# Split-precision query and key operands for the score matmuls, a shared SBUF region for raw weights and attention buffers, and a new step order on the tensor and vector engines

A Trainium2 kernel in raw Bass, reviewed for correctness before it was run.

## The reference

~~~python
import numpy as np
import jax
import jax.numpy as jnp
def _softmax(x, axis=-1):
    return jax.nn.softmax(x, axis=axis)
def _gelu(x):
    return jax.nn.gelu(x, approximate=True)
def _silu(x):
    return jax.nn.silu(x)
def _sigmoid(x):
    return jax.nn.sigmoid(x)
def _layernorm(x, axis=-1, eps=1e-05):
    m = jnp.mean(x, axis=axis, keepdims=True)
    v = jnp.var(x, axis=axis, keepdims=True)
    return (x - m) / jnp.sqrt(v + eps)
def _scatter_add(tgt, idx, src, axis=0):
    return tgt.at[idx].add(src)
def _segment_sum(src, seg, n):
    return jax.ops.segment_sum(src, seg, n)
kernel_name = 'mk_adj_preln_d1_adj_r2_c2107b'
def setup_inputs(seed: int=0):
    np.random.seed(seed)
    _w = jnp.asarray
    def _rec_inputs():
        import jax
        import jax.numpy as jnp
        _gk = jax.random.key(seed)
        x = -0.0001538 + 1 * jax.random.normal(jax.random.fold_in(_gk, 1), (128, 128, 384), jnp.float32)
        _a = jax.random.bernoulli(jax.random.fold_in(_gk, 2), 0.03125, (128, 128, 128))
        _a = jnp.logical_or(_a, jnp.eye(128, dtype=bool))
        adj = _a
        return (x, adj)
    x, adj = _rec_inputs()
    def _L0_gnn_setup():
        import jax, jax.numpy as jnp
        import numpy as np
        B, S, H = (4, 1024, 384)
        NUM_HEADS = 6
        HEAD_SIZE = H // NUM_HEADS
        NEG = -9000000000000000.0
        def _heads(x):
            b, s, _ = x.shape
            return x.reshape(b, s, NUM_HEADS, HEAD_SIZE).transpose(0, 2, 1, 3)
        key = jax.random.key(seed)
        ks = jax.random.split(key, 10)
        seq_inputs = jax.random.normal(ks[0], (B, S, H), dtype=jnp.float32)
        gm = jax.random.randint(ks[1], (B, S, S), 0, 2) > 0
        graph_mask = gm | jnp.eye(S, dtype=bool)[None]
        sc = 1.0 / np.sqrt(H)
        Wq = jax.random.normal(ks[2], (H, H), dtype=jnp.float32) * sc
        bq = jnp.zeros((H,), dtype=jnp.float32)
        Wk = jax.random.normal(ks[3], (H, H), dtype=jnp.float32) * sc
        bk = jnp.zeros((H,), dtype=jnp.float32)
        Wv = jax.random.normal(ks[4], (H, H), dtype=jnp.float32) * sc
        bv = jnp.zeros((H,), dtype=jnp.float32)
        Wf = jax.random.normal(ks[5], (H, H), dtype=jnp.float32) * sc
        bf = jnp.zeros((H,), dtype=jnp.float32)
        return {'seq_inputs': seq_inputs, 'Wq': Wq, 'bq': bq, 'Wk': Wk, 'bk': bk, 'Wv': Wv, 'bv': bv, 'Wf': Wf, 'bf': bf, 'graph_mask': graph_mask}
    _L0_gnn_all = _L0_gnn_setup()
    _L0_gnn_in = {k: v for k, v in _L0_gnn_all.items() if k in ('Wq', 'bq', 'Wk', 'bk', 'Wv', 'bv', 'Wf', 'bf')}
    del _L0_gnn_all
    return {'x': x, 'adj': adj, 'L0_gnn_Wq': _L0_gnn_in['Wq'], 'L0_gnn_bq': _L0_gnn_in['bq'], 'L0_gnn_Wk': _L0_gnn_in['Wk'], 'L0_gnn_bk': _L0_gnn_in['bk'], 'L0_gnn_Wv': _L0_gnn_in['Wv'], 'L0_gnn_bv': _L0_gnn_in['bv'], 'L0_gnn_Wf': _L0_gnn_in['Wf'], 'L0_gnn_bf': _L0_gnn_in['bf']}
def reference(x, adj, L0_gnn_Wq, L0_gnn_bq, L0_gnn_Wk, L0_gnn_bk, L0_gnn_Wv, L0_gnn_bv, L0_gnn_Wf, L0_gnn_bf):
    import jax
    import jax.numpy as jnp
    def _L0_gnn_ref(seq_inputs, Wq, bq, Wk, bk, Wv, bv, Wf, bf, graph_mask):
        import jax, jax.numpy as jnp
        import numpy as np
        B, S, H = (4, 1024, 384)
        NUM_HEADS = 6
        HEAD_SIZE = H // NUM_HEADS
        NEG = -9000000000000000.0
        def _heads(x):
            b, s, _ = x.shape
            return x.reshape(b, s, NUM_HEADS, HEAD_SIZE).transpose(0, 2, 1, 3)
        q = _heads(seq_inputs @ Wq + bq)
        k = _heads(seq_inputs @ Wk + bk)
        v = _heads(seq_inputs @ Wv + bv)
        scores = jnp.einsum('bhqd,bhkd->bhqk', q, k) / np.sqrt(HEAD_SIZE)
        bias = jnp.where(graph_mask, 0.0, NEG)[:, None]
        probs = jax.nn.softmax(scores + bias, axis=-1)
        ctx = jnp.einsum('bhqk,bhkd->bhqd', probs, v)
        ctx = ctx.transpose(0, 2, 1, 3).reshape(seq_inputs.shape[0], seq_inputs.shape[1], H)
        return ctx @ Wf + bf
    h = jnp.maximum(_layernorm(x, axis=-1), 0.0)
    x = x + _L0_gnn_ref(h, L0_gnn_Wq, L0_gnn_bq, L0_gnn_Wk, L0_gnn_bk, L0_gnn_Wv, L0_gnn_bv, L0_gnn_Wf, L0_gnn_bf, adj)
    return x
_drawn_inputs = setup_inputs
def setup_inputs(seed=0):
    import zlib
    import numpy as np
    out = dict(_drawn_inputs(seed))
    spreads = {'L0_gnn_bq': (0.0, 0.67),
     'L0_gnn_bk': (0.0, 0.8),
     'L0_gnn_bv': (0.0, 0.1),
     'L0_gnn_bf': (0.0, 0.1)}
    factors = {}
    for name, (base, spread) in spreads.items():
        noise = np.random.default_rng([zlib.crc32(name.encode()), seed]).standard_normal(out[name].shape)
        drawn = base * np.exp(spread * noise) if base else spread * noise
        out[name] = jnp.asarray(drawn.astype(out[name].dtype))
    for name, factor in factors.items():
        out[name] = (out[name] * factor).astype(out[name].dtype)
    return out
~~~

## The kernel before

This version passed the check below.

~~~python
from contextlib import ExitStack
import concourse.bass as bass
from concourse import mybir
F32 = mybir.dt.float32
F32R = mybir.dt.float32r
U8 = mybir.dt.uint8
ALU = mybir.AluOpType
ACT = mybir.ActivationFunctionType
P = 128
RING = 8
GROUP = 4
LEAD_M = 11
LEAD_N = 9
LEAD_H = 8
LEAD_V = 1
LEAD_X = 4
NORM_EPS = 1e-5
MASKED = 9000000000000000.0
def bass_preln_graph_attention(nc, x, adj, Wq, bq, Wk, bk, Wv, bv, Wf, bf, out):
    B, S, H = x.shape
    C = H // P
    D = 64
    NH = H // D
    HALF = NH // 2
    ROOT = 0.125
    O_RING = 4
    N_RING = 4
    TILES = 2 * C
    SHARE = [[0], [1, 2], [3, 4], [5]]
    assert S == P and H == C * P and C == 3 and D * NH == H and B % RING == 0
    START, FIRST = -LEAD_M, GROUP
    LOOPS = (B - LEAD_M - FIRST) // RING
    SPLIT_AT = (START + 4, START + 7, START + 8, START + 9)
    AFTER, END = FIRST + RING * LOOPS, B + 1
    with ExitStack() as ctx:
        def sb(name, shape, dt=F32):
            return ctx.enter_context(nc.sbuf_tensor(name, shape, dt))
        def psum(name, shape):
            return ctx.enter_context(nc.psum_tensor(name, shape, F32))
        def sem(name):
            return ctx.enter_context(nc.semaphore(name))
        w_raw = sb("w_raw", [P, 4, C, H])
        w_hi = sb("w_hi", [P, 4, C, H], F32R)
        w_lo = sb("w_lo", [P, 4, C, H], F32R)
        bias_qk = sb("bias_qk", [P, TILES])
        bv_rows = sb("bv_rows", [P, H])
        bf_rows = sb("bf_rows", [P, H])
        ident = sb("ident", [P, P])
        minus_half = sb("minus_half", [P, 1])
        table_probe = sb("table_probe", [P, 1])
        x_in = sb("x_in", [P, RING, H])
        x_bf = sb("x_bf", [P, RING, H])
        h_rows = sb("h_rows", [P, 2, H])
        hT_hi = sb("hT_hi", [P, C, RING, P], F32R)
        hT_lo = sb("hT_lo", [P, C, RING, P], F32R)
        qkT = sb("qkT", [P, TILES, 2, GROUP * P])
        v_rows = sb("v_rows", [P, RING, H])
        adj_in = sb("adj_in", [P, 2, GROUP, P], U8)
        mask = sb("mask", [P, 2, P])
        neg_scores = sb("neg_scores", [P, NH, P])
        neg_max = sb("neg_max", [P, NH])
        probs = sb("probs", [P, NH, P])
        row_sum = sb("row_sum", [P, NH])
        inv_sum = sb("inv_sum", [P, NH])
        probs_n = sb("probs_n", [P, NH, P])
        pT = sb("pT", [P, 2, NH, P])
        cT_hi = sb("cT_hi", [P, 2, C, P], F32R)
        cT_lo = sb("cT_lo", [P, 2, C, P], F32R)
        out_rows = sb("out_rows", [P, O_RING, H])
        bn = sb("bn", [P, N_RING, 6])
        mean_var = sb("mean_var", [P, N_RING, 2])
        var_eps = sb("var_eps", [P, N_RING, 1])
        rstd = sb("rstd", [P, N_RING, 1])
        shift = sb("shift", [P, N_RING, 1])
        ps_even = psum("ps_even", [P, 512])
        ps_odd = psum("ps_odd", [P, 512])
        ps_pT = psum("ps_pT", [P, 2, 512])
        ps_ctx = psum("ps_ctx", [P, 512])
        ps_hT = psum("ps_hT", [P, 512])
        ps_v = psum("ps_v", [P, 512])
        ps_qk = psum("ps_qk", [P, 512])
        w_loaded = [sem(f"w_loaded{i}") for i in range(4)]
        b_loaded = sem("b_loaded")
        x_loaded = [sem(f"x_loaded{i}") for i in range(RING)]
        adj_loaded = [sem(f"adj_loaded{i}") for i in range(2)]
        out_stored = [sem(f"out_stored{i}") for i in range(O_RING)]
        zeroed = sem("zeroed")
        consts_ready = sem("consts_ready")
        w_hi_ready = sem("w_hi_ready")
        w_lo_ready = sem("w_lo_ready")
        bn_done = sem("bn_done")
        moments = sem("moments")
        var_ready = sem("var_ready")
        rstd_done = sem("rstd_done")
        norm_ready = sem("norm_ready")
        h_ready = sem("h_ready")
        hT_ready = sem("hT_ready")
        hT_hi_ready = sem("hT_hi_ready")
        hT_split = sem("hT_split")
        qk_ready = sem("qk_ready")
        qk_drained = sem("qk_drained")
        v_ready = sem("v_ready")
        v_drained = sem("v_drained")
        x_bf_ready = sem("x_bf_ready")
        mask_ready = sem("mask_ready")
        scores_ready = sem("scores_ready")
        masked = sem("masked")
        exp_done = sem("exp_done")
        inv_ready = sem("inv_ready")
        probs_ready = sem("probs_ready")
        pT_ready = sem("pT_ready")
        pT_drained = sem("pT_drained")
        ctx_ready = sem("ctx_ready")
        cT_hi_ready = sem("cT_hi_ready")
        cT_split = sem("cT_split")
        proj_ready = sem("proj_ready")
        out_ready = sem("out_ready")
        pool_passed, dve_passed = sem("pool_passed"), sem("dve_passed")
        adj_rows = adj
        W_Q, W_K, W_V, W_F = range(4)
        w_dram = [w.rearrange("(c p) n -> p c n", p=P) for w in (Wq, Wk, Wv, Wf)]
        def count(it, s, per=1, plus=0):
            return it * (RING * per) + (s * per + plus)
        def lap(it, s, ring=RING):
            return it * (RING // ring) + (s // ring + 1)
        def wait(eng, semaphore, value):
            if not isinstance(value, int) or value > 0:
                eng.wait_ge(semaphore, value)
        def held(eng, value):
            return value if isinstance(value, int) else eng.snap(value)
        def inside(it, s):
            return not isinstance(it, int) or 0 <= s < B
        def run(eng, step):
            for s in range(START, FIRST):
                step(0, s)
            with eng.Fori(0, LOOPS) as it:
                for s in range(FIRST, FIRST + RING):
                    step(it, s)
            for s in range(AFTER, END):
                step(0, s)
        def group_tiles(it, s):
            g = s // GROUP + 1
            if isinstance(it, int) and not 0 <= g < B // GROUP:
                return []
            return [(t, it * (2 * TILES) + (g * TILES + t)) for t in SHARE[s % GROUP]]
        def hT_bank(it, s):
            return ps_ctx if isinstance(it, int) and s < LEAD_H and s % 2 else ps_hT
        def second_bank(it, s):
            return ps_odd if isinstance(it, int) and s < 0 else ps_v
        def out_bank(s):
            return (ps_v, ps_qk)[len(SHARE[s % GROUP]) - 1]
        def tiles_before(it, s, place):
            s -= 1
            while len(SHARE[s % GROUP]) <= place:
                s -= 1
            made = s // GROUP * TILES + TILES + SHARE[s % GROUP][place] + 1
            if isinstance(it, int):
                return min(made, B // GROUP * TILES)
            return it * (2 * TILES) + made
        block = ctx.enter_context(nc.Block())
        @block.sync
        def _(sp):
            LEAD = 13
            LEAD_ADJ = 2 * GROUP
            def at(it, s):
                return held(sp, count(it, s))
            def load_x(it, s):
                if inside(it, s):
                    here = at(it, s)
                    wait(sp, x_bf_ready, count(it, s, plus=1 - RING))
                    wait(sp, h_ready, count(it, s, plus=1 - RING))
                    sp.dma_start(x_in[:, s % RING, :], x[bass.ds(here, 1), :, :].rearrange("b p n -> (b p) n")).then_inc(x_loaded[s % RING], 16)
            def load_adj(it, s):
                if inside(it, s) and s % GROUP == 0:
                    here, made = at(it, s), held(sp, count(it, s, plus=-GROUP))
                    if not isinstance(it, int):
                        sp.wait_ge(adj_loaded[s // GROUP % 2], 16)
                    wait(sp, mask_ready, made)
                    sp.dma_start(adj_in[:, s // GROUP % 2, :, :], adj_rows[:, bass.ds(here, GROUP), :]).then_inc(adj_loaded[s // GROUP % 2], 16)
            def load_w(i):
                sp.dma_start(w_raw[:, i, :, :], w_dram[i]).then_inc(w_loaded[i], 16)
            def store(it, s):
                here = at(it, s)
                wait(sp, out_ready, count(it, s, plus=1))
                sp.dma_start(out[bass.ds(here, 1), :, :].rearrange("b p n -> (b p) n"), out_rows[:, s % O_RING, :]).then_inc(out_stored[s % O_RING], 16)
            for s in range(GROUP):
                load_x(0, s)
            load_w(W_Q)
            load_x(0, GROUP)
            load_x(0, GROUP + 1)
            load_w(W_K)
            with nc.allow_non_contiguous_dma("biases, a column for each chunk of features"):
                sp.dma_start(bias_qk[:, 0:C], bq.rearrange("(c p) -> p c", p=P)).then_inc(b_loaded, 16)
                sp.dma_start(bias_qk[:, C:TILES], bk.rearrange("(c p) -> p c", p=P)).then_inc(b_loaded, 16)
            load_w(W_V)
            sp.dma_start(bv_rows[:], bv.rearrange("(a n) -> a n", a=1).broadcast_to([P, H])).then_inc(b_loaded, 16)
            sp.dma_start(bf_rows[:], bf.rearrange("(a n) -> a n", a=1).broadcast_to([P, H])).then_inc(b_loaded, 16)
            for s in range(GROUP + 2, RING):
                load_x(0, s)
            load_w(W_F)
            for s in range(LEAD_ADJ):
                load_adj(0, s)
            for s in range(RING, LEAD):
                load_x(0, s)
            loops = (B - LEAD) // RING
            with sp.Fori(0, loops) as it:
                for s in range(RING):
                    store(it, s)
                    load_x(it, s + LEAD)
                    load_adj(it, s + LEAD_ADJ)
            for s in range(RING * loops, B):
                store(0, s)
                load_x(0, s + LEAD)
                load_adj(0, s + LEAD_ADJ)
            for i in range(O_RING):
                sp.wait_ge(out_stored[i], 16 * (B // O_RING))
        @block.gpsimd
        def _(pool):
            pool.memset(ident[:], 0.0).then_inc(zeroed, 1)
            pool.memset(minus_half[:], -0.5).then_inc(consts_ready, 1)
            pool.wait_ge(zeroed, 1)
            pool.affine_select(out=ident[:], in_=ident[:], compare_op=ALU.not_equal, fill=1.0, base=0,
                               pattern=[[-1, P]], channel_multiplier=1).then_inc(consts_ready, 1)
            pool.wait_ge(consts_ready, 2)
            def norm_factors(it, s):
                if not inside(it, s):
                    return
                r = s % N_RING
                wait(pool, h_ready, count(it, s, plus=1 - N_RING))
                wait(pool, var_ready, count(it, s, plus=1))
                pool.tensor_tensor(rstd[:, r, :], var_eps[:, r, :], minus_half[:], ALU.pow).then_inc(rstd_done, 1)
                wait(pool, rstd_done, count(it, s, plus=1))
                pool.sem_inc(pool_passed)
                pool.tensor_scalar(shift[:, r, :], mean_var[:, r, 0:1], rstd[:, r, :], -1.0, ALU.mult, ALU.mult).then_inc(norm_ready, 1)
            def make_mask(it, s):
                if not inside(it, s):
                    return
                wait(pool, masked, count(it, s - 2, NH, NH))
                wait(pool, adj_loaded[s // GROUP % 2], lap(it, s) * 16)
                pool.sem_inc(pool_passed)
                pool.tensor_scalar(mask[:, s % 2, :], adj_in[:, s // GROUP % 2, s % GROUP, :], -1.0,
                                   MASKED / ROOT, ALU.add, ALU.mult).then_inc(mask_ready, 1)
            def add_bf(it, s):
                if not inside(it, s):
                    return
                if isinstance(it, int) and s == 0:
                    pool.wait_ge(b_loaded, 64)
                wait(pool, out_ready, count(it, s, plus=1 - RING))
                wait(pool, x_loaded[s % RING], lap(it, s) * 16)
                pool.tensor_tensor(x_bf[:, s % RING, :], x_in[:, s % RING, :], bf_rows[:], ALU.add).then_inc(x_bf_ready, 1)
            def normalise(it, s):
                if not inside(it, s):
                    return
                wait(pool, pT_ready, count(it, s))
                wait(pool, inv_ready, count(it, s, plus=1))
                pool.sem_inc(pool_passed)
                for h in range(NH):
                    last = pool.tensor_scalar(probs_n[:, h, :], probs[:, h, :], inv_sum[:, h:h + 1], 1.0,
                                              ALU.mult, ALU.mult)
                last.then_inc(probs_ready, 1)
            def step(it, s):
                make_mask(it, s + 1)
                add_bf(it, s + LEAD_X)
                normalise(it, s)
                norm_factors(it, s + LEAD_M)
            run(pool, step)
        @block.scalar
        def _(act):
            act.wait_ge(consts_ready, 2)
            act.activation(table_probe[:], minus_half[:], ACT.Exp)
            def layer_norm(it, s):
                if not inside(it, s):
                    return
                wait(act, hT_ready, count(it, s, plus=-1))
                wait(act, x_loaded[s % RING], lap(it, s) * 16)
                wait(act, norm_ready, count(it, s, plus=1))
                act.activation(h_rows[:, s % 2, :], x_in[:, s % RING, :], ACT.Relu,
                               bias=shift[:, s % N_RING, :], scale=rstd[:, s % N_RING, :]).then_inc(h_ready, 1)
            def exps(it, s):
                if not inside(it, s):
                    return
                wait(act, probs_ready, count(it, s))
                for h in range(NH):
                    wait(act, masked, count(it, s, NH, h + 1))
                    last = act.activation(probs[:, h, :], neg_scores[:, h, :], ACT.Exp,
                                          bias=neg_max[:, h:h + 1], scale=-1.0, accum_out=row_sum[:, h:h + 1])
                last.then_inc(exp_done, 1)
            def hT_to_hi(it, s):
                if not inside(it, s):
                    return
                wait(act, hT_ready, count(it, s, plus=1))
                act.activation(hT_hi[:, :, s % RING, :], hT_bank(it, s)[:, 0:H].rearrange("p (c n) -> p c n", c=C),
                               ACT.Copy).then_inc(hT_hi_ready, 1)
            def drain_qk(it, s):
                for place, (t, number) in enumerate(group_tiles(it, s)):
                    if isinstance(it, int) and number == 0:
                        act.wait_ge(b_loaded, 64)
                    wait(act, qk_ready, number + 1)
                    act.activation(qkT[:, t, (s // GROUP + 1) % 2, :], (ps_qk, second_bank(it, s))[place][:, :], ACT.Identity,
                                   bias=bias_qk[:, t:t + 1]).then_inc(qk_drained, 1)
            def drain_pT(it, s):
                if not inside(it, s):
                    return
                wait(act, pT_ready, count(it, s, plus=1))
                act.activation(pT[:, s % 2, :, :].rearrange("p (b h) n -> p b (h n)", b=2), ps_pT[:, :, 0:HALF * P],
                               ACT.Copy).then_inc(pT_drained, 1)
            def step(it, s):
                exps(it, s)
                layer_norm(it, s + LEAD_N)
                drain_qk(it, s)
                hT_to_hi(it, s + LEAD_H)
                drain_pT(it, s)
                if isinstance(it, int) and s in SPLIT_AT:
                    i = SPLIT_AT.index(s)
                    act.wait_ge(w_loaded[i], 16)
                    act.activation(w_hi[:, i, :, :], w_raw[:, i, :, :], ACT.Copy).then_inc(w_hi_ready, 1)
            run(act, step)
        @block.tensor
        def _(pe):
            pe.wait_ge(consts_ready, 2)
            def three_passes(o, hi, lo, w_hi_part, w_lo_part, stationary_w=False):
                n = 0
                for c in range(C):
                    for a, w in ((hi, w_hi_part), (hi, w_lo_part), (lo, w_hi_part)):
                        lhsT, rhs = (w(c), a(c)) if stationary_w else (a(c), w(c))
                        last = pe.matmul(o, lhsT, rhs, start=(n == 0), stop=(n == 3 * C - 1))
                        n += 1
                return last
            def scores(it, s):
                if not inside(it, s):
                    return
                g = s // GROUP
                if s % GROUP == 0:
                    wait(pe, qk_drained, it * (2 * TILES) + (g + 1) * TILES)
                wait(pe, masked, count(it, s, NH))
                j = (s % GROUP) * P
                for h in range(NH):
                    rows = slice(D * (h % 2), D * (h % 2) + D)
                    bank = (ps_even, ps_odd)[h % 2]
                    last = pe.matmul(bank[:, (h // 2) * P:(h // 2 + 1) * P],
                                     qkT[rows, h // 2, g % 2, j:j + P], qkT[rows, C + h // 2, g % 2, j:j + P],
                                     start=True, stop=True)
                last.then_inc(scores_ready, 1)
            def context(it, s):
                if not inside(it, s):
                    return
                wait(pe, v_drained, count(it, s, plus=1))
                wait(pe, cT_split, count(it, s))
                wait(pe, pT_drained, count(it, s, plus=1))
                for h in range(NH):
                    o = D * (h % 2)
                    last = pe.matmul(ps_ctx[o:o + D, (h // 2) * P:(h // 2 + 1) * P],
                                     v_rows[:, s % RING, h * D:(h + 1) * D], pT[:, s % 2, h, :],
                                     start=True, stop=True)
                last.then_inc(ctx_ready, 1)
            def transpose_h(it, s):
                if not inside(it, s):
                    return
                wait(pe, hT_split, count(it, s - (isinstance(it, int) and s < LEAD_H)))
                wait(pe, h_ready, count(it, s, plus=1))
                for c in range(C):
                    last = pe.transpose(hT_bank(it, s)[:, c * P:(c + 1) * P], h_rows[:, s % 2, c * P:(c + 1) * P], ident[:])
                last.then_inc(hT_ready, 1)
            def project_v(it, s):
                if not inside(it, s):
                    return
                step_s = s - LEAD_V
                if isinstance(it, int) and s == 0:
                    pe.wait_ge(w_lo_ready, W_V + 1)
                wait(pe, v_drained, count(it, s))
                wait(pe, out_ready, count(it, step_s - 1))
                if not isinstance(it, int) or step_s > 1:
                    wait(pe, qk_drained, tiles_before(it, step_s, 1))
                wait(pe, hT_split, count(it, s, plus=1))
                r = s % RING
                three_passes(ps_v[:, 0:H], lambda c: hT_hi[:, c, r, :], lambda c: hT_lo[:, c, r, :],
                             lambda c: w_hi[:, W_V, c, :], lambda c: w_lo[:, W_V, c, :]).then_inc(v_ready, 1)
            def project_qk(it, s):
                g = s // GROUP + 1
                slots = slice(g % 2 * GROUP, g % 2 * GROUP + GROUP)
                for place, (t, number) in enumerate(group_tiles(it, s)):
                    if t == 0:
                        wait(pe, hT_split, count(it, g * GROUP, plus=GROUP))
                    if place and second_bank(it, s) is ps_v:
                        wait(pe, v_drained, count(it, s + LEAD_V, plus=1))
                    elif place:
                        wait(pe, qk_drained, tiles_before(it, s, 1))
                    else:
                        wait(pe, qk_drained, tiles_before(it, s, 0))
                    i, m = (W_Q, W_K)[t // C], t % C
                    if isinstance(it, int) and g == 0:
                        pe.wait_ge(w_lo_ready, i + 1)
                    cols = slice(m * P, (m + 1) * P)
                    three_passes((ps_qk, second_bank(it, s))[place][:, :],
                                 lambda c: hT_hi[:, c, slots, :], lambda c: hT_lo[:, c, slots, :],
                                 lambda c: w_hi[:, i, c, cols], lambda c: w_lo[:, i, c, cols],
                                 stationary_w=True).then_inc(qk_ready, 1)
            def project_out(it, s):
                if not inside(it, s):
                    return
                if isinstance(it, int) and s == 0:
                    pe.wait_ge(w_lo_ready, W_F + 1)
                tiles = group_tiles(it, s + 1)
                if len(tiles) == 2:
                    wait(pe, qk_drained, tiles[0][1] + 1)
                elif inside(it, s + 1 + LEAD_V):
                    wait(pe, v_drained, count(it, s + 1 + LEAD_V, plus=1))
                wait(pe, out_ready, count(it, s))
                wait(pe, cT_split, count(it, s, plus=1))
                r = s % 2
                three_passes(out_bank(s + 1)[:, 0:H], lambda c: cT_hi[:, r, c, :], lambda c: cT_lo[:, r, c, :],
                             lambda c: w_hi[:, W_F, c, :], lambda c: w_lo[:, W_F, c, :]).then_inc(proj_ready, 1)
            def transpose_probs(it, s):
                if not inside(it, s):
                    return
                wait(pe, pT_drained, count(it, s))
                wait(pe, probs_ready, count(it, s, plus=1))
                for h in range(NH):
                    c = (h % HALF) * P
                    last = pe.transpose(ps_pT[:, h // HALF, c:c + P], probs_n[:, h, :], ident[:])
                last.then_inc(pT_ready, 1)
            def step(it, s):
                project_v(it, s + LEAD_V)
                context(it, s - 1)
                project_qk(it, s)
                filled = len(group_tiles(it, s)) > 0
                if not filled:
                    scores(it, s + 1)
                project_out(it, s - 1)
                transpose_h(it, s + LEAD_H)
                if filled:
                    scores(it, s + 1)
                transpose_probs(it, s)
            run(pe, step)
        @block.vector
        def _(dve):
            def row_moments(it, s):
                if not inside(it, s):
                    return
                r = s % N_RING
                wait(dve, norm_ready, count(it, s, plus=1 - N_RING))
                wait(dve, x_loaded[s % RING], lap(it, s) * 16)
                dve.bn_stats(bn[:, r, :], x_in[:, s % RING, :]).then_inc(bn_done, 1)
                wait(dve, bn_done, count(it, s, plus=1))
                dve.sem_inc(dve_passed)
                dve.bn_aggr(mean_var[:, r, :], bn[:, r, :]).then_inc(moments, 1)
                wait(dve, moments, count(it, s, plus=1))
                dve.tensor_scalar(var_eps[:, r, :], mean_var[:, r, 1:2], NORM_EPS, None, ALU.add).then_inc(var_ready, 1)
            def mask_and_max(it, s):
                if not inside(it, s):
                    return
                wait(dve, mask_ready, count(it, s, plus=1))
                wait(dve, scores_ready, count(it, s, plus=1))
                dve.sem_inc(dve_passed)
                for h in range(NH):
                    bank = (ps_even, ps_odd)[h % 2]
                    dve.tensor_tensor_reduce(neg_scores[:, h, :], bank[:, (h // 2) * P:(h // 2 + 1) * P],
                                             mask[:, s % 2, :], -ROOT, 3.0e38, ALU.add, ALU.min,
                                             neg_max[:, h:h + 1]).then_inc(masked, 1)
            def split_context(it, s):
                if not inside(it, s):
                    return
                r = s % 2
                wait(dve, ctx_ready, count(it, s, plus=1))
                dve.tensor_copy(cT_hi[:, r, :, :].rearrange("p c n -> p (c n)"), ps_ctx[:, 0:H]).then_inc(cT_hi_ready, 1)
                wait(dve, cT_hi_ready, count(it, s, plus=1))
                dve.tensor_tensor(cT_lo[:, r, :, :].rearrange("p c n -> p (c n)"), ps_ctx[:, 0:H],
                                  cT_hi[:, r, :, :].bitcast(F32).rearrange("p c n -> p (c n)"),
                                  ALU.subtract).then_inc(cT_split, 1)
            def invert_sums(it, s):
                if not inside(it, s):
                    return
                wait(dve, exp_done, count(it, s, plus=1))
                dve.reciprocal(inv_sum[:], row_sum[:]).then_inc(inv_ready, 1)
            def hT_to_lo(it, s):
                if not inside(it, s):
                    return
                wait(dve, hT_hi_ready, count(it, s, plus=1))
                dve.tensor_tensor(hT_lo[:, :, s % RING, :], hT_bank(it, s)[:, 0:H].rearrange("p (c n) -> p c n", c=C),
                                  hT_hi[:, :, s % RING, :].bitcast(F32), ALU.subtract).then_inc(hT_split, 1)
            def drain_v(it, s):
                if not inside(it, s):
                    return
                if isinstance(it, int) and s == 0:
                    dve.wait_ge(b_loaded, 64)
                wait(dve, v_ready, count(it, s, plus=1))
                dve.tensor_tensor(v_rows[:, s % RING, :], ps_v[:, 0:H], bv_rows[:], ALU.add).then_inc(v_drained, 1)
            def residual(it, s):
                if not inside(it, s):
                    return
                wait(dve, x_bf_ready, count(it, s, plus=1))
                wait(dve, out_stored[s % O_RING], (lap(it, s, O_RING) - 1) * 16)
                wait(dve, proj_ready, count(it, s, plus=1))
                dve.tensor_tensor(out_rows[:, s % O_RING, :], out_bank(s + 1)[:, 0:H], x_bf[:, s % RING, :],
                                  ALU.add).then_inc(out_ready, 1)
            def step(it, s):
                drain_v(it, s + LEAD_V)
                split_context(it, s - 1)
                invert_sums(it, s)
                residual(it, s - 1)
                hT_to_lo(it, s + LEAD_H)
                row_moments(it, s + LEAD_M)
                mask_and_max(it, s + 1)
                if isinstance(it, int) and s in SPLIT_AT:
                    i = SPLIT_AT.index(s)
                    dve.wait_ge(w_hi_ready, i + 1)
                    dve.tensor_tensor(w_lo[:, i, :, :], w_raw[:, i, :, :], w_hi[:, i, :, :].bitcast(F32),
                                      ALU.subtract).then_inc(w_lo_ready, 1)
            run(dve, step)
_INS = ["x", "adj", "L0_gnn_Wq", "L0_gnn_bq", "L0_gnn_Wk", "L0_gnn_bk", "L0_gnn_Wv", "L0_gnn_bv", "L0_gnn_Wf", "L0_gnn_bf"]
def kernel(**inputs):
    import numpy as _np
    import concourse.bacc as _bacc
    from concourse import mybir as _mybir
    from concourse.bass_utils import run_bass_kernel_spmd as _run
    nc = _bacc.Bacc("TRN2", target_bir_lowering=False, num_devices=1)
    arrays, args = {}, []
    for name in _INS:
        a = _np.asarray(inputs[name])
        if name == "adj":
            a = a.transpose(1, 0, 2)
        a = _np.ascontiguousarray(a)
        arrays[f"in_{name}_dram"] = a
        args.append(nc.dram_tensor(f"in_{name}_dram", a.shape, _mybir.dt.from_np(a.dtype), kind="ExternalInput").ap())
    shape = inputs["x"].shape
    args.append(nc.dram_tensor("out_0_dram", shape, _mybir.dt.from_np(_np.dtype("float32")), kind="ExternalOutput").ap())
    bass_preln_graph_attention(nc, *args)
    r = _run(nc, [arrays], core_ids=[0])
    return r.results[0]["out_0_dram"]
~~~

## The change

The score matmuls move from plain fp32 on 64 feature rows to three float32r passes on all 128 rows. Each drained query or key tile is kept as a high part from the scalar engine and a low part from the vector engine. Keys sit in a block layout with zeroed halves, so one 256-column matmul serves two heads. To make room, `w_raw` shares its memory with the value rows, scores, probabilities and transposed probabilities, and the value ring shrinks to four. The tensor and vector steps are reordered to fit the new work.

~~~diff
--- before.py
+++ after.py
@@ -23,11 +23,13 @@
     NH = H // D
     HALF = NH // 2
     ROOT = 0.125
     O_RING = 4
+    V_RING = 4
     N_RING = 4
     TILES = 2 * C
     SHARE = [[0], [1, 2], [3, 4], [5]]
+    TILE = [(0, 0), (0, 1), (1, 0), (0, 2), (1, 1), (1, 2)]
     assert S == P and H == C * P and C == 3 and D * NH == H and B % RING == 0
     START, FIRST = -LEAD_M, GROUP
     LOOPS = (B - LEAD_M - FIRST) // RING
     SPLIT_AT = (START + 4, START + 7, START + 8, START + 9)
@@ -38,9 +40,8 @@
         def psum(name, shape):
             return ctx.enter_context(nc.psum_tensor(name, shape, F32))
         def sem(name):
             return ctx.enter_context(nc.semaphore(name))
-        w_raw = sb("w_raw", [P, 4, C, H])
         w_hi = sb("w_hi", [P, 4, C, H], F32R)
         w_lo = sb("w_lo", [P, 4, C, H], F32R)
         bias_qk = sb("bias_qk", [P, TILES])
         bv_rows = sb("bv_rows", [P, H])
@@ -52,29 +53,32 @@
         x_bf = sb("x_bf", [P, RING, H])
         h_rows = sb("h_rows", [P, 2, H])
         hT_hi = sb("hT_hi", [P, C, RING, P], F32R)
         hT_lo = sb("hT_lo", [P, C, RING, P], F32R)
-        qkT = sb("qkT", [P, TILES, 2, GROUP * P])
-        v_rows = sb("v_rows", [P, RING, H])
+        HI, LO = range(2)
+        q_parts = sb("q_parts", [P, 2, C, 2, GROUP * P], F32R)
+        k_parts = sb("k_parts", [P, 2, 2, C, GROUP, 2, P], F32R)
         adj_in = sb("adj_in", [P, 2, GROUP, P], U8)
         mask = sb("mask", [P, 2, P])
-        neg_scores = sb("neg_scores", [P, NH, P])
         neg_max = sb("neg_max", [P, NH])
-        probs = sb("probs", [P, NH, P])
         row_sum = sb("row_sum", [P, NH])
         inv_sum = sb("inv_sum", [P, NH])
-        probs_n = sb("probs_n", [P, NH, P])
-        pT = sb("pT", [P, 2, NH, P])
+        pieces = (V_RING * H, NH * P, NH * P, NH * P, 2 * NH * P)
+        shared = sb("shared", [P, sum(pieces)])
+        w_raw = shared[:, 0:4 * C * H].rearrange("p (w c n) -> p w c n", w=4, c=C)
+        views = [shared[:, sum(pieces[:i]):sum(pieces[:i + 1])] for i in range(5)]
+        v_rows = views[0].rearrange("p (r n) -> p r n", r=V_RING)
+        neg_scores, probs, probs_n = [v.rearrange("p (h n) -> p h n", h=NH) for v in views[1:4]]
+        pT = views[4].rearrange("p (r h n) -> p r h n", r=2, h=NH)
         cT_hi = sb("cT_hi", [P, 2, C, P], F32R)
         cT_lo = sb("cT_lo", [P, 2, C, P], F32R)
         out_rows = sb("out_rows", [P, O_RING, H])
         bn = sb("bn", [P, N_RING, 6])
         mean_var = sb("mean_var", [P, N_RING, 2])
         var_eps = sb("var_eps", [P, N_RING, 1])
         rstd = sb("rstd", [P, N_RING, 1])
         shift = sb("shift", [P, N_RING, 1])
-        ps_even = psum("ps_even", [P, 512])
-        ps_odd = psum("ps_odd", [P, 512])
+        ps_sc = [psum(f"ps_sc{i}", [P, 512]) for i in range(2)]
         ps_pT = psum("ps_pT", [P, 2, 512])
         ps_ctx = psum("ps_ctx", [P, 512])
         ps_hT = psum("ps_hT", [P, 512])
         ps_v = psum("ps_v", [P, 512])
@@ -97,9 +101,11 @@
         hT_ready = sem("hT_ready")
         hT_hi_ready = sem("hT_hi_ready")
         hT_split = sem("hT_split")
         qk_ready = sem("qk_ready")
+        qk_hi_ready = sem("qk_hi_ready")
         qk_drained = sem("qk_drained")
+        k_zeroed = sem("k_zeroed")
         v_ready = sem("v_ready")
         v_drained = sem("v_drained")
         x_bf_ready = sem("x_bf_ready")
         mask_ready = sem("mask_ready")
@@ -145,9 +151,25 @@
             return [(t, it * (2 * TILES) + (g * TILES + t)) for t in SHARE[s % GROUP]]
         def hT_bank(it, s):
             return ps_ctx if isinstance(it, int) and s < LEAD_H and s % 2 else ps_hT
         def second_bank(it, s):
-            return ps_odd if isinstance(it, int) and s < 0 else ps_v
+            return ps_sc[1] if isinstance(it, int) and s < 0 else ps_v
+        def k_rows(e):
+            return slice(e * D, e * D + D)
+        def k_zeros(group, e):
+            return k_parts[k_rows(e), group % 2, :, :, :, 1 - e, :].rearrange("p a c j n -> p (a c j) n")
+        def zero_k(eng, group, e):
+            to = k_zeros(group, e)
+            eng.tensor_scalar(to, ident[k_rows(e), None, :].broadcast_to([D, to.shape[1], P]), 0.0, None,
+                              ALU.mult).then_inc(k_zeroed, 1)
+        def tile_parts(it, s, t, part):
+            kind, c = TILE[t]
+            par = (s // GROUP + 1) % 2
+            if kind == 0:
+                return [(slice(0, P), q_parts[:, part, c, par, :].rearrange("p (j n) -> p j n", j=GROUP))]
+            return [(k_rows(e), k_parts[k_rows(e), par, part, c, :, e, :]) for e in range(2)]
+        def head_scores(h):
+            return ps_sc[h // 4][:, h % 4 * P:h % 4 * P + P]
         def out_bank(s):
             return (ps_v, ps_qk)[len(SHARE[s % GROUP]) - 1]
         def tiles_before(it, s, place):
             s -= 1
@@ -262,13 +284,19 @@
                 make_mask(it, s + 1)
                 add_bf(it, s + LEAD_X)
                 normalise(it, s)
                 norm_factors(it, s + LEAD_M)
+                if isinstance(it, int) and s == SPLIT_AT[-1]:
+                    for e in range(2):
+                        zero_k(pool, 1, e)
+                        pool.wait_ge(k_zeroed, 3 + e)
             run(pool, step)
         @block.scalar
         def _(act):
             act.wait_ge(consts_ready, 2)
             act.activation(table_probe[:], minus_half[:], ACT.Exp)
+            to = k_zeros(0, 1)
+            act.activation(to, ident[k_rows(1), None, :].broadcast_to([D, to.shape[1], P]), ACT.Copy, scale=0.0).then_inc(k_zeroed, 1)
             def layer_norm(it, s):
                 if not inside(it, s):
                     return
                 wait(act, hT_ready, count(it, s, plus=-1))
@@ -295,10 +323,13 @@
                 for place, (t, number) in enumerate(group_tiles(it, s)):
                     if isinstance(it, int) and number == 0:
                         act.wait_ge(b_loaded, 64)
                     wait(act, qk_ready, number + 1)
-                    act.activation(qkT[:, t, (s // GROUP + 1) % 2, :], (ps_qk, second_bank(it, s))[place][:, :], ACT.Identity,
-                                   bias=bias_qk[:, t:t + 1]).then_inc(qk_drained, 1)
+                    kind, c = TILE[t]
+                    for rows, to in tile_parts(it, s, t, HI):
+                        last = act.activation(to, (ps_qk, second_bank(it, s))[place][rows, :].rearrange("p (j n) -> p j n", j=GROUP),
+                                              ACT.Identity, bias=bias_qk[rows, kind * C + c:kind * C + c + 1])
+                    last.then_inc(qk_hi_ready, 1)
             def drain_pT(it, s):
                 if not inside(it, s):
                     return
                 wait(act, pT_ready, count(it, s, plus=1))
@@ -330,17 +361,18 @@
                 if not inside(it, s):
                     return
                 g = s // GROUP
                 if s % GROUP == 0:
+                    if isinstance(it, int) and g < 2:
+                        pe.wait_ge(k_zeroed, 2 * g + 2)
                     wait(pe, qk_drained, it * (2 * TILES) + (g + 1) * TILES)
                 wait(pe, masked, count(it, s, NH))
                 j = (s % GROUP) * P
-                for h in range(NH):
-                    rows = slice(D * (h % 2), D * (h % 2) + D)
-                    bank = (ps_even, ps_odd)[h % 2]
-                    last = pe.matmul(bank[:, (h // 2) * P:(h // 2 + 1) * P],
-                                     qkT[rows, h // 2, g % 2, j:j + P], qkT[rows, C + h // 2, g % 2, j:j + P],
-                                     start=True, stop=True)
+                for c in range(C):
+                    o = ps_sc[c // 2][:, c % 2 * 2 * P:(c % 2 + 1) * 2 * P]
+                    for n, (a, b) in enumerate(((HI, HI), (HI, LO), (LO, HI))):
+                        last = pe.matmul(o, q_parts[:, a, c, g % 2, j:j + P], k_parts[:, g % 2, b, c, s % GROUP, :, :],
+                                         start=(n == 0), stop=(n == 2))
                 last.then_inc(scores_ready, 1)
             def context(it, s):
                 if not inside(it, s):
                     return
@@ -349,9 +381,9 @@
                 wait(pe, pT_drained, count(it, s, plus=1))
                 for h in range(NH):
                     o = D * (h % 2)
                     last = pe.matmul(ps_ctx[o:o + D, (h // 2) * P:(h // 2 + 1) * P],
-                                     v_rows[:, s % RING, h * D:(h + 1) * D], pT[:, s % 2, h, :],
+                                     v_rows[:, s % V_RING, h * D:(h + 1) * D], pT[:, s % 2, h, :],
                                      start=True, stop=True)
                 last.then_inc(ctx_ready, 1)
             def transpose_h(it, s):
                 if not inside(it, s):
@@ -386,9 +418,9 @@
                     elif place:
                         wait(pe, qk_drained, tiles_before(it, s, 1))
                     else:
                         wait(pe, qk_drained, tiles_before(it, s, 0))
-                    i, m = (W_Q, W_K)[t // C], t % C
+                    i, m = (W_Q, W_K)[TILE[t][0]], TILE[t][1]
                     if isinstance(it, int) and g == 0:
                         pe.wait_ge(w_lo_ready, i + 1)
                     cols = slice(m * P, (m + 1) * P)
                     three_passes((ps_qk, second_bank(it, s))[place][:, :],
@@ -425,16 +457,18 @@
                 project_qk(it, s)
                 filled = len(group_tiles(it, s)) > 0
                 if not filled:
                     scores(it, s + 1)
+                transpose_h(it, s + LEAD_H)
                 project_out(it, s - 1)
-                transpose_h(it, s + LEAD_H)
+                transpose_probs(it, s)
                 if filled:
                     scores(it, s + 1)
-                transpose_probs(it, s)
             run(pe, step)
         @block.vector
         def _(dve):
+            dve.wait_ge(consts_ready, 2)
+            zero_k(dve, 0, 0)
             def row_moments(it, s):
                 if not inside(it, s):
                     return
                 r = s % N_RING
@@ -452,10 +486,9 @@
                 wait(dve, mask_ready, count(it, s, plus=1))
                 wait(dve, scores_ready, count(it, s, plus=1))
                 dve.sem_inc(dve_passed)
                 for h in range(NH):
-                    bank = (ps_even, ps_odd)[h % 2]
-                    dve.tensor_tensor_reduce(neg_scores[:, h, :], bank[:, (h // 2) * P:(h // 2 + 1) * P],
+                    dve.tensor_tensor_reduce(neg_scores[:, h, :], head_scores(h),
                                              mask[:, s % 2, :], -ROOT, 3.0e38, ALU.add, ALU.min,
                                              neg_max[:, h:h + 1]).then_inc(masked, 1)
             def split_context(it, s):
                 if not inside(it, s):
@@ -477,15 +510,24 @@
                     return
                 wait(dve, hT_hi_ready, count(it, s, plus=1))
                 dve.tensor_tensor(hT_lo[:, :, s % RING, :], hT_bank(it, s)[:, 0:H].rearrange("p (c n) -> p c n", c=C),
                                   hT_hi[:, :, s % RING, :].bitcast(F32), ALU.subtract).then_inc(hT_split, 1)
+            def qk_to_lo(it, s):
+                for place, (t, number) in enumerate(group_tiles(it, s)):
+                    wait(dve, qk_hi_ready, number + 1)
+                    kind, c = TILE[t]
+                    for (rows, to), (_, hi) in zip(tile_parts(it, s, t, LO), tile_parts(it, s, t, HI)):
+                        last = dve.scalar_tensor_tensor(to, (ps_qk, second_bank(it, s))[place][rows, :].rearrange("p (j n) -> p j n", j=GROUP),
+                                                        bias_qk[rows, kind * C + c:kind * C + c + 1], hi.bitcast(F32),
+                                                        ALU.add, ALU.subtract)
+                    last.then_inc(qk_drained, 1)
             def drain_v(it, s):
                 if not inside(it, s):
                     return
                 if isinstance(it, int) and s == 0:
                     dve.wait_ge(b_loaded, 64)
                 wait(dve, v_ready, count(it, s, plus=1))
-                dve.tensor_tensor(v_rows[:, s % RING, :], ps_v[:, 0:H], bv_rows[:], ALU.add).then_inc(v_drained, 1)
+                dve.tensor_tensor(v_rows[:, s % V_RING, :], ps_v[:, 0:H], bv_rows[:], ALU.add).then_inc(v_drained, 1)
             def residual(it, s):
                 if not inside(it, s):
                     return
                 wait(dve, x_bf_ready, count(it, s, plus=1))
@@ -496,11 +538,12 @@
             def step(it, s):
                 drain_v(it, s + LEAD_V)
                 split_context(it, s - 1)
                 invert_sums(it, s)
-                residual(it, s - 1)
+                qk_to_lo(it, s)
                 hT_to_lo(it, s + LEAD_H)
                 row_moments(it, s + LEAD_M)
+                residual(it, s - 1)
                 mask_and_max(it, s + 1)
                 if isinstance(it, int) and s in SPLIT_AT:
                     i = SPLIT_AT.index(s)
                     dve.wait_ge(w_hi_ready, i + 1)
~~~

## The check

The check is the build for the chip, then a run in the instruction-level simulator with its race detector on. The run must end, and the outputs must be finite and agree with the reference within bounds. The ways it can end:

A. it passes
B. a data race: two accesses to the same memory (SBUF, PSUM or DRAM) that nothing orders, a PSUM bank conflict among them
C. a semaphore race: a wait that different increments can meet, or an increment or clear that is not ordered with a wait and can change what the wait sees
D. deadlock or hang: instructions wait on each other for ever, whether the build finds the cycle, the simulator stops, or the run times out
E. NaN or inf turns up in an output or on the way
F. wrong values: finite, but they differ from the reference by more than the check allows
G. a read of memory that was never written or still holds another tile's data, or an access out of bounds
H. the build refuses the kernel: no space, an operand or instruction that the hardware rules do not allow, or a check of the builder such as low-precision accumulation
I. the chip stops the program with an error

## The review, before the run

**Space.** The new tiles add 24576 B per partition: `q_parts` 24576, `k_parts` 49152 and `shared` 21504 replace 70656 B. The total is about 202.7 kB. The Trainium skill's SBUF page gives about 208 KiB (212992 B) usable, so it fits. PSUM still uses eight banks.

**`shared` aliasing.** `w_raw` covers columns 0–4607. The new occupants are:
- `v_rows` 0–1535
- `neg_scores` to 2303
- `probs` to 3071
- `probs_n` to 3839
- `pT` from 3840

The last raw reads are for i=3 at step -2. DVE does `wait_ge(w_hi_ready, i + 1)`, so ACT's four reads precede every later DVE write. The first overwrite is `drain_v(0)` at step -1. `exps(0)` waits on `masked`, `normalise(0)` on `inv_ready`, and `drain_pT(0)` follows `exps(0)`. All of these trail DVE's `w_lo` subtractions. Safe.

**Value ring of 4.** `drain_v(s+1)` overwrites v(s-3). It waits for `v_ready`, which PE raises two steps after `context(s-3)`. Safe.

**Key zeros.** `k_zeros(group, e)` merges (2,3,4) at a uniform stride of 256 into 24 blocks and covers both HI and LO. Data goes to slot e and zeros to slot 1-e of the same rows, so they are disjoint. Parity 0 is zeroed by ACT and DVE, parity 1 by Pool. PE waits for 2 at g=0 and 4 at g=1. Both waits fall in the prologue, at steps -1 and 3.

**`k_zeroed` has three incrementers.** A wait for 2 would be ambiguous if Pool could count early. Pool's first increment comes after `norm_factors(9)`, which waits `var_ready` ≥ 10 from DVE and `h_ready` ≥ 6 from ACT. Both come after those engines' own zeroing. The first two counts are therefore always ACT and DVE. Pool's waits for 3 and 4 cannot stall.

**Drain chain.** PE raises `qk_ready`, ACT writes HI and raises `qk_hi_ready`, and DVE writes LO and raises `qk_drained`. There is one increment per tile, placed on the last of the one or two instructions. The first PE reuse of `ps_qk`, `ps_v` or `ps_sc[1]` after a query or key tile comes behind a wait on `qk_drained`, which now follows both bank readers. ACT and DVE never read one bank together for the same tile. In a two-tile step, `project_out` enters `ps_qk` only after `tiles[0][1] + 1`.

**Tile order.** The first K tile (t=2) is now at step -3 and needs `w_lo_ready` ≥ 2. DVE provides it at the end of step -4, whose needs PE meets within step -4.

**Parity reuse.** Group g+1 overwrites the parity of group g-1. Its `qk_ready` follows that group's last `scores` in PE order.

**Deadlock.** In step s:
- `qk_to_lo(s)` needs only `project_qk(s)` and ACT.
- `hT_to_lo(s+8)` needs `transpose_h(s+8)`, now before `project_out`.
- `residual(s-1)` needs `project_out(s-1)`, whose tile and `cT_split` waits are met earlier in DVE's step.
- `transpose_probs(s)` needs `invert_sums(s)`, also earlier.

`residual` now follows `row_moments(s+11)`. That x load is issued after `store(s-2)`, which needs only the residual of DVE step s-1. No cycle. The tail with no tiles (s ≥ 124) keeps its order.

**Banks and flags.** Chunks 0 and 1 share `ps_sc[0]`. Chunk 1's `start` clears bits, not data, and chunk 0's three passes are already finished. This matches the accumulation rule on the Trainium skill's PSUM page. `head_scores(h)` maps h to bank h//4, column (h%4)·128, in agreement with chunk h//2 and slot h%2.

**Numerics.** LO is (psum + bias) − HI with the same bias column. Dropping lo·lo is negligible.

**Least trust.** The least certain place is `zero_k` on Pool: a float32r output, a stride-0 source, and no `sem_inc(pool_passed)` between the wait and the second call. Close behind is the three-engine `k_zeroed`. Nothing shown forbids either.

A 71%, B 6%, C 6%, D 4%, E 1%, F 3%, G 2%, H 6%, I 1%

Forecast: A

## The result

The version passed the check.

## An earlier try

An earlier version of this change failed with a data race:

~~~text
RaceCondition: Serialization hazard (Pool instruction with Q7 core 0 reading SBUF partitions 64-79 then Pool instruction with Q7 core 4 reading SBUF partitions 64-79): the earlier instruction is Pool instruction #9 and engine Pool is only synchronized with Pool instructions through #8 when the current instruction issues; two Q7 cores both reading, or both writing, the same 16 SBUF partitions at the same time can corrupt data and hang the Pool engine (seen on trn2 hardware). Make the Pool engine wait for the earlier instruction's completion before it issues the current one.
Earlier instruction:
I-306 :  PL TensorScalarPtr wait:S[consts_ready]>=2 out=[dt.float32r@k_parts_set+786432:[[12288, 64], [256, 24], [1, 128]]] in=[dt.float32@ident_set+8192:[[128, 64], [0, 24], [1, 128]], 0] op0=AluOpType.mult reverse0=False op1=AluOpType.bypass reverse1=False apply_transpose=False is_tensor_scalar_addr=False is_scalar_tensor_tensor=False is_tensor_tensor_scan=False negate_second_output=False  update:S[k_zeroed]++1
Current instruction:
[cut]
~~~

From that version to this one:

~~~diff
--- before.py
+++ after.py
@@ -244,8 +244,6 @@
             pool.affine_select(out=ident[:], in_=ident[:], compare_op=ALU.not_equal, fill=1.0, base=0,
                                pattern=[[-1, P]], channel_multiplier=1).then_inc(consts_ready, 1)
             pool.wait_ge(consts_ready, 2)
-            zero_k(pool, 0, 1)
-            pool.wait_ge(consts_ready, 2)
             def norm_factors(it, s):
                 if not inside(it, s):
                     return
@@ -290,11 +288,14 @@
                 if isinstance(it, int) and s == SPLIT_AT[-1]:
                     for e in range(2):
                         zero_k(pool, 1, e)
+                        pool.wait_ge(k_zeroed, 3 + e)
             run(pool, step)
         @block.scalar
         def _(act):
             act.wait_ge(consts_ready, 2)
             act.activation(table_probe[:], minus_half[:], ACT.Exp)
+            to = k_zeros(0, 1)
+            act.activation(to, ident[k_rows(1), None, :].broadcast_to([D, to.shape[1], P]), ACT.Copy, scale=0.0).then_inc(k_zeroed, 1)
             def layer_norm(it, s):
                 if not inside(it, s):
                     return
~~~

## Why

**Pool zeroing: the one place with a failed run behind it.** In the earlier try Pool ran `zero_k(pool, 0, 1)`, followed by `pool.wait_ge(consts_ready, 2)`. That semaphore does not count the zeroing, which increments `k_zeroed`. The printed instruction writes `k_parts_set+786432`. Since 786432 = 64 × 12288, this is partition 64, offset 0: the group 0, e = 1 zeroing.

The message says that Q7 core 0 read partitions 64-79 for it, and core 4 for the later instruction. On the tool's account, then, cores are dealt from an instruction's first partition. A 64-row instruction starting at partition 64 therefore puts cores 0-3 on rows that a 128-row instruction gives to cores 4-7. The later instruction is cut, so which one it was is not settled.

The present version moves that zeroing to the scalar engine and puts `pool.wait_ge(k_zeroed, 3 + e)` after each remaining Pool zeroing.
- The e = 0 zeroing uses cores 0-3 on partitions 0-63, the same rows those cores have in a full-width instruction.
- The wait for 3 holds back the e = 1 zeroing. The Trainium skill's GPSIMD page says an instruction completes only when all eight cores are done, and that a core starts the next instruction after finishing its share of the last, so this wait also covers the preceding `shift` instruction, whose cores 4-7 read partitions 64-127.
- The wait for 4 holds back the next `make_mask`.

**What the counts on `k_zeroed` mean.** PE's wait for 2 must mean the scalar and vector zeroings. At step -2 Pool first runs `norm_factors(9)`, which waits for `var_ready` ≥ 10 and `h_ready` ≥ 6. Both follow those engines' own zeroing. PE's waits sit in steps -1 and 3, both in the unrolled prologue, where `isinstance(it, int)` holds.

**Vector order.** `qk_drained` is now raised by the vector engine. In a two-tile step `project_out(s-1)` waits for `tiles[0][1] + 1`, and `residual(s-1)` waits for `proj_ready`. `qk_to_lo` stands before `residual`, so the tile is drained first. With `residual` first, the vector engine would stand at `residual` waiting for PE. PE would stand at `project_out` waiting for `qk_to_lo`, which comes later in the vector step: a deadlock (not run).

**Later residual, reused bank.** `residual(s-1)` may read `ps_qk` late in step s. `project_qk(s+1)` overwrites that bank, and for that tile it waits only for `qk_drained`. It is held because `project_v(s+2)` precedes it on PE and waits `out_ready, count(it, step_s - 1)`, which is s, the count after `residual(s-1)`.

**Later residual, x loads.** `residual(s-1)` now follows `row_moments(s+11)`. With `LEAD = 13`, SP issues that load after `store(s-2)`, which needs only `residual(s-2)`. With 12 it would follow `store(s-1)`, and the two would wait on each other (not run).

**Tile order.** The first key tile, t = 2, comes at step -3 and needs `w_lo_ready` ≥ 2, which the vector engine raises at the end of step -4. A key tile at step -4 would wait for an increment placed behind its own drain (not run).

**Shared region.** The vector engine subtracts weight 3 at step -2, after `w_hi_ready` reaches 4. `drain_v(0)` comes one step later in the same stream. `exps(0)` follows `masked`, and `normalise(0)` follows `inv_ready`; both are raised later by the vector engine.

**Numbers.** HI and LO use the same bias column `kind * C + c`, and the zeroed halves keep the two heads of a chunk apart. The pass shows the result within bounds. It does not show the margin, nor what each of the three passes contributes.

## On a chip

The simulator pass does not show how a chip rounds float32r operands, and so how large the score error is there; nothing shown settles that. That the Pool core overlap is a hardware matter rests on the tool message, which says it was "seen on trn2 hardware".

## The review in hindsight

The forecast was right. What carried it was tracing the moved work in engine order: "`residual(s-1)` needs `project_out(s-1)`, whose tile and `cT_split` waits are met earlier in DVE's step". The semaphore argument also holds: "The first two counts are therefore always ACT and DVE."

There is one real flaw. `zero_k` on Pool was rightly named as the place of least trust, but for a float32r output, a stride-0 source and a missing `sem_inc`. The waits after it were judged only for stalling: "Pool's waits for 3 and 4 cannot stall." The review never said what they protect. They separate 64-row Pool instructions starting at partition 64 from full-width ones, where different Q7 cores touch the same rows. The earlier try failed on exactly that hazard. The Pool code showed the shape before any run: `k_rows(1)` starts at 64 while `make_mask` and `norm_factors` cover all 128 partitions. The `shared` aliasing, the value ring and the parity reuse were closed correctly.

## What to carry to other kernels

When a Pool instruction starts at a partition other than 0, check the Pool instructions before and after it that nothing orders against it, for other cores both reading, or both writing, the same rows, and between two that clash put an explicit drain on Pool or a Pool wait that counts the completion of the earlier one or of a Pool instruction issued after it. Repeating a wait that the engine has already passed orders nothing new. When a semaphore moves to another engine, walk that engine's new program order against every waiter, and check that a shared counter's value can be met only by the increments it is meant to count.
